# A change to a kernel

A Trainium2 kernel in raw Bass. Each change is traced through the code before it is run; then its result is given, and at the end why.

## The inputs

From the reference program:

~~~python
kernel_name = 'mk_conv_preact_d4_conv_nhwc256_r4_08f536'
~~~

The reference program's inputs, by name, type and shape:

~~~text
x: float32 [8, 16, 16, 64]
L0_conv_weight: float32 [144, 16, 16]
L0_conv_bias: float32 [16, 16]
L0_conv_gamma: float32 [16]
L0_conv_beta: float32 [16]
L0_conv_alpha: float32 [1]
L1_conv_Wq: float32 [64, 64]
L1_conv_Wk: float32 [64, 64]
L1_conv_Wv: float32 [64, 64]
L1_conv_w_lr: float32 [64]
L1_conv_w_forget: float32 [64]
L1_conv_w_eta: float32 [64]
L1_conv_w1_0: float32 [64, 128]
L1_conv_w2_0: float32 [128, 64]
L1_conv_w1_1: float32 [64, 128]
L1_conv_w2_1: float32 [128, 64]
L2_conv_W_qkv: float32 [192, 64]
L3_conv_in_w: float32 [64, 192]
L3_conv_in_b: float32 [192]
L3_conv_out_w: float32 [64, 64]
L3_conv_out_b: float32 [64]
L3_conv_gamma: float32 [64]
L3_conv_beta: float32 [64]
~~~

## The kernel

This version passes the check below. Parts that the changes do not touch are left out, as marked.

~~~python
from contextlib import ExitStack
import numpy as np
import concourse.bass as bass
from concourse import mybir
F32 = mybir.dt.float32
BF16 = mybir.dt.bfloat16
ALU = mybir.AluOpType
ACT = mybir.ActivationFunctionType
AX_X = mybir.AxisListType.X
B, H, W, C = 8, 16, 16, 64
BH, J = 2, 4
HW = H * W
POS = J * HW
NT = 2 * POS
P = 128
E1 = 128
NS = H
# ... lines 18 to 21 left out
BANK = 512
GEPS = 1e-5
# ... lines 24 to 32 left out
CONST_COLS = {}
# ... lines 34 to 41 stand in the diff
NCONST = _const_layout()
# ... lines 43 to 53 left out
def conv_attn_scan_kernel(nc, xs_d, band_d, const_d, param_d, out_d):
    ctx = ExitStack()
    with ctx:
        def sb(name, shape):
            return ctx.enter_context(nc.sbuf_tensor(name, shape, F32))
        sems = {}
        def sem(name):
            if name not in sems:
                sems[name] = ctx.enter_context(nc.semaphore(name))
            return sems[name]
        ps = ctx.enter_context(nc.psum_tensor("ps", [P, 8, BANK], F32))
# ... lines 65 to 67 left out
        def cst(name, rows=P):
            a, b = CONST_COLS[name]
            return const[0:rows, a:b]
        def par(name):
            a, b = PARAM_COLS[name]
            return param[:, a:b]
        ident = cst("ident")
# ... lines 75 to 94 left out
        gst = sb("gst", [P, 4, 256])
# ... lines 96 to 99 left out
        csm = sb("csm", [P, 8, 2])
# ... lines 101 to 107 left out
        nsm = sb("nsm", [P, 8, J])
        kraw = sb("kraw", [P, POS])
        qraw = sb("qraw", [P, POS])
        nrm = sb("nrm", [P, POS])
# ... lines 112 to 118 stand in the diff
        gsum = sb("gsum", [6, J * NS])
        vals = sb("vals", [6, J * NS])
        eta_e = sb("eta_e", [P, NS * 8])
        keep_e = sb("keep_e", [P, NS * 8])
        eta_d = sb("eta_d", [P, NS * J])
        keep_d = sb("keep_d", [P, NS * J])
        lrn = sb("lrn", [P, NS])
        we = mem_cols(3, 8 * C)
        w10 = mem_cols(J * E1)
        wd = mem_cols(3, J * E1)
        qe = mem_cols(3, 8 * C)
        q10 = mem_cols(J * E1)
        tok_lr = mem_cols(4, P)
        tok_raw = mem_cols(4, P)
        dz0_tok = mem_cols(P)
        dh_tok = mem_cols(P)
        mem_cols(BANK + 2 * P)
        zero = sb("zero", [P, BANK])
        zero_bf = zero[:, 0:BANK // 2].bitcast(BF16)
        act_u = sb("act_u", [P, 2, P])
# ... lines 139 to 141 left out
        w11 = wd[:, 1, :]
        z_e = sb("z_e", [P, 2, P])
        z_f = sb("z_f", [P, 2, P])
        z_p = sb("z_p", [P, 2, P])
        z_t0 = sb("z_t0", [P, 2, P])
        h1bd = sb("h1bd", [P, P])
        k_inv = sb("k_inv", [P, 2 * J * BH])
        q_inv = sb("q_inv", [P, 2 * J * BH])
        rbd = sb("rbd", [P, P])
        dhbd = sb("dhbd", [P, P])
        dz1 = sb("dz1", [P, P])
# ... lines 153 to 157 left out
        hf = sb("hf", [P, POS])
# ... lines 159 to 168 left out
        acc = hf
        prod = (prod2[:, 0], prod2[:, 1], uf[:, 0:POS], uf[:, POS:2 * POS])
        def momentum(m, pairs=slice(0, J)):
# ... lines 172 to 178 stand in the diff
        mem_again, att_again, conv_again = carve(arena_mem), carve(arena_att), carve(arena_conv)
        lam = mem_again(B * ROW)
        inp = mem_again(B * ROW)
        sw = mem_again(B * ROW)
        rw = att_again(B * ROW)
# ... lines 184 to 195 left out
        cm = sb("cm", [P, 2 * C])
        bout = sb("bout", [P, C])
        ysq = qt
        yv = sb("yv", [P, 2 * B])
# ... lines 200 to 215 left out
        def _(sp):
            sp.dma_start(xs[:, :, :], xs_d).then_inc(sem("x_in"), 16)
            sp.dma_start(const[:, :], const_d).then_inc(sem("const_in"), 16)
# ... lines 219 to 225 left out
        def _(pool):
# ... lines 227 to 229 left out
            pool.memset(k_all[:, :], 0.0).then_inc(sem("pool_set"), 1)
# ... lines 231 to 278 stand in the diff
                pool.memset(buf[:, :].rearrange("p (n s) -> p n s", s=length + 1)[:, :, 0], 0.0).then_inc(sem("pool_set"), 1)
# ... lines 280 to 286 stand in the diff
                    pool.wait_ge(sem("odd_sum"), n // 2)
                pool.tensor_tensor(prod[0], prod[0], prod[1 + n // 2 % 2], ALU.add).then_inc(sem("odd_sum"), 1)
            pool.wait_ge(sem("pv_ready"), NK + 1)
            pool.tensor_tensor(xc[:, acc_half(0)], acc[:, acc_half(0)], xc[:, acc_half(0)], ALU.add).then_inc(sem("x3_ready"), 1)
# ... lines 291 to 297 stand in the diff
                pool.tensor_tensor(seq_w(inp, 2 * n, 2 * n + 2), bhw(rest)[:, 2 * n:2 * n + 2], bhw(silu)[:, 2 * n:2 * n + 2],
# ... lines 299 to 308 left out
                both_along_h(n)
# ... lines 310 to 318 stand in the diff
        def _(act):
            act.preload_act_table_set("sqrt_and_others")
# ... lines 321 to 326 stand in the diff
                               scale=csm[:, 4, m:m + 1]).then_inc(sem("relu"), 1)
                act.activation(relu_n[:, m, :], ps[:, m, :], ACT.Relu, bias=csm[:, 7, m:m + 1],
                               scale=csm[:, 6, m:m + 1]).then_inc(sem("relu"), 1)
            act.wait_ge(sem("x1_tp"), 1)
            for n in (1, 0):
# ... lines 332 to 337 stand in the diff
            act.wait_ge(sem("kq_done"), 1)
            act.activation(sq[:, :, :], ps[:, 2:4, :], ACT.Square).then_inc(sem("kq_sq"), 1)
            act.preload_act_table_set("sqrt_and_others")
            act.activation(kraw[:, :], psf[:, 2 * BANK:4 * BANK], ACT.Copy).then_inc(sem("kraw"), 1)
            act.wait_ge(sem("kq_sum"), 1)
            act.activation(k_inv[:, :], ps[:, 0, 0:2 * J * BH], ACT.Sqrt).then_inc(sem("kq_norm"), 1)
# ... lines 344 to 347 left out
            for b2 in range(BH):
                act.activation(v_neg[:, :].rearrange("p (t j g w) -> p g t j w", t=NS, j=J, g=BH)[64 * b2:64 * b2 + 64, b2],
                               psf[64 * b2:64 * b2 + 64, 6 * BANK:8 * BANK].rearrange("p (j t w) -> p t j w", j=J, t=NS),
                               ACT.Copy, scale=-1.0).then_inc(sem("v_ready"), 1)
            act.activation(qraw[:, :], psf[:, 4 * BANK:6 * BANK], ACT.Copy).then_inc(sem("qraw"), 1)
            act.wait_ge(sem("kq_sum"), 2)
# ... lines 354 to 361 stand in the diff
                    act.activation(z_sq[:, i, :], ps[:, 4, P * i:P * i + P], ACT.Square).then_inc(sem(squared), 1)
                def tanh(i, out, y, th):
                    act.wait_ge(sem(y), t + 1)
                    act.activation(out, z_y[:, i, :], ACT.Tanh, scale=GS * GC).then_inc(sem(th), 1)
                def turned(bank, m, tp, cp, scale=1.0):
                    act.wait_ge(sem(tp), t + 1)
                    act.activation(we[:, 1, :] if m == 1 else wd[:, m, :], ps[:, bank, :], ACT.Copy, scale=scale).then_inc(sem(cp), 1)
                def evicted(out, bank, col, done, ready):
                    act.wait_ge(sem(done), t + 1)
# ... lines 371 to 392 stand in the diff
                for n in range(4):
                    act.wait_ge(sem("zf_done"), 4 * i + n + 1)
                    act.activation(uf[:, n * BANK:(n + 1) * BANK], ps[:, UP_BANKS[i][n], :], ACT.Gelu_apprx_tanh).then_inc(sem("uf_ready"), 1)
# ... lines 396 to 401 stand in the diff
            dph_scale = float((C // NHD) ** -0.5)
            for half, (first, end) in enumerate(EXP_PARTS):
                act.wait_ge(sem("sub_ready"), half + 1)
                act.activation(ex[:, first * P:end * P], att[:, first:end, :].rearrange("p k n -> p (k n)"), ACT.Exp,
                               scale=dph_scale).then_inc(sem("exp_done"), 1)
            def spread_heads(n, slot):
                if n >= 2:
                    act.wait_ge(sem("att_tp"), n - 1)
                act.activation(attx[n % 2][:, :].rearrange("p (h d) -> p h d", d=C // NHD),
                               psf[:, 6 * BANK + slot * P:6 * BANK + (slot + 1) * P].unsqueeze(2).broadcast_to([P, P, C // NHD]),
                               ACT.Copy).then_inc(sem("attx_ready"), 1)
            for n in range(NK + 1):
# ... lines 414 to 419 stand in the diff
                act.wait_ge(sem("feat_done"), 2 * n + 1)
                act.activation(seq_w(lam, 2 * n, 2 * n + 2), bhw(ps[:, n, :], 2), ACT.Sigmoid, bias=par("scan_b")[:, 0:1])\
# ... lines 422 to 431 left out
            for n in range(4):
                act.wait_ge(sem("inp_ready"), n + 1)
                act.activation(seq_b(inp_b, n), seq_w(inp, 2 * n, 2 * n + 2), ACT.Copy).then_inc(sem("inp_b"), 1)
            for n in range(4):
# ... lines 436 to 445 stand in the diff
            def link(ins):
                linked[0] += 1
                ins.then_inc(sem("dve_link"), 1)
                dve.wait_ge(sem("dve_link"), linked[0])
            dve.wait_ge(sem("gsum0"), 1)
# ... lines 451 to 457 stand in the diff
                return xpad[:, q, :, 1:C + 1].rearrange("p b (g k) -> p b g k", k=2)
# ... lines 459 to 466 stand in the diff
                dve.tensor_tensor(inner(q), inner(q), group_cols(3), ALU.mult).then_inc(sem("xpad_ready"), 1)
            dve.wait_ge(sem("param_in"), 16)
            for m in range(2):
                dve.wait_ge(sem("conv_done"), m + 1)
                link(dve.bn_stats(cstat[:, m, :], ps[:, m, :]))
                link(dve.bn_aggr(cmv[:, m, :], cstat[:, m, :]))
            mean, var = cmv[:, :, 0], cmv[:, :, 1]
            link(dve.tensor_tensor(csum[:, 0, :], mean, par("conv_bias"), ALU.add))
            link(dve.tensor_tensor(csum[:, 1, :], csum[:, 0, :], csum[:, 0, :], ALU.mult))
            dve.tensor_tensor(csum[:, 1, :], csum[:, 1, :], var, ALU.add).then_inc(sem("csum"), 1)
# ... lines 477 to 484 stand in the diff
            link(dve.tensor_tensor(csm[:, 5, :], csm[:, 3, :], par("conv_beta"), ALU.add))
            dve.tensor_scalar(alpha_n[:, :], par("conv_alpha"), -1.0, None, ALU.mult)
            dve.tensor_scalar(csm[:, 6:8, :], csm[:, 4:6, :], -1.0, None, ALU.mult).then_inc(sem("caff"), 1)
# ... lines 488 to 493 left out
            def group_norm(n):
# ... lines 495 to 510 left out
                link(last)
                link(dve.tensor_tensor(nsm[:, 4, :], nmv[:, :, 0], nmv[:, :, 0], ALU.mult))
                dve.tensor_copy(nsm[:, 6, :], nmv[:, :, 0])
                dve.tensor_tensor(nsm[:, 7, :], nsm[:, 4, :], nmv[:, :, 1], ALU.add).then_inc(sem("npart"), 1)
# ... lines 515 to 531 stand in the diff
               .then_inc(sem("vals"), 1)
            dve.wait_ge(sem("kq_norm"), 1)
            link(dve.tensor_scalar(k_inv[:, :], k_inv[:, :], 1e-12, None, ALU.max))
            link(dve.reciprocal(k_inv[:, :], k_inv[:, :]))
            dve.tensor_copy(nrm[:, :].rearrange("p (n c) -> p n c", c=C),
                            k_inv[:, :].unsqueeze(2).broadcast_to([P, 2 * J * BH, C])).then_inc(sem("k_spread"), 1)
# ... lines 538 to 540 left out
            for b2 in range(BH):
                s = slice(64 * b2, 64 * b2 + 64)
                last = dve.tensor_tensor(kbd[:, :].rearrange("p (t j g w) -> p g t j w", t=NS, j=J, g=BH)[s, b2],
# ... lines 544 to 549 stand in the diff
                                ps[:, 6, 128 * i:128 * i + 128].rearrange("p (g j t) -> p g j t", g=BH, j=J))
            for i, buf in ((0, eta_d), (1, keep_d)):
# ... lines 552 to 564 stand in the diff
                dve.tensor_tensor(by_pair(w11 if m == 1 else we[:, m, :]), momentum(m), by_pair(qe[:, m, :]), ALU.add)\
                   .then_inc(sem(new), 1)
            def updated_w10(count):
# ... lines 568 to 606 stand in the diff
            dve.tensor_tensor(qt[:, :], qraw[:, :], psf[:, 4 * BANK:6 * BANK], ALU.mult).then_inc(sem("qt_ready"), 1)
            dve.wait_ge(sem("w20_new"), NS + 1)
            link(dve.tensor_reduce(wms[:, 0, :], we[:, 0, :].rearrange("p (b d) -> p d b", b=8), AX_X, ALU.add))
            dve.tensor_scalar(wme[:, 0, :], wms[:, 0, :], 1.0 / B, None, ALU.mult).then_inc(sem("wm_sum"), 1)
            dve.wait_ge(sem("w21_new"), NS + 1)
            link(dve.tensor_reduce(wms[:, 2, :], we[:, 2, :].rearrange("p (b d) -> p d b", b=8), AX_X, ALU.add))
            dve.tensor_scalar(wme[:, 2, :], wms[:, 2, :], 1.0 / B, None, ALU.mult).then_inc(sem("wm_sum"), 1)
            dve.wait_ge(sem("hf_done"), 1)
            dve.tensor_tensor(hf[:, :], psf[:, 4 * BANK:6 * BANK], qt[:, :], ALU.add).then_inc(sem("hf_ready"), 1)
# ... lines 616 to 620 left out
            dve.tensor_scalar(wout[0:C, :], par("out_w")[0:C, 0:C], par("ln_gamma")[0:C], None, ALU.mult).then_inc(sem("wout"), 1)
# ... lines 622 to 640 left out
            for first, end in EXP_PARTS:
                dve.tensor_tensor(att[:, first:end, :], scores[:, first:end, :],
                                  mx[:, :].unsqueeze(1).broadcast_to([P, end - first, P]), ALU.subtract).then_inc(sem("sub_ready"), 1)
# ... lines 644 to 659 left out
            for n in range(NK):
                times_v(n)
                if n == 1:
                    dve.wait_ge(sem("exp_done"), 2)
                    link(dve.tensor_reduce(rs[:, :], ex.rearrange("p (k n) -> p n k", k=NK), AX_X, ALU.add))
                    dve.reciprocal(rs[:, :], rs[:, :]).then_inc(sem("att_ready"), 1)
# ... lines 666 to 672 left out
            for half in (acc_half(0), acc_half(1)):
                dve.tensor_tensor(acc[:, half], acc[:, half], att_cols_of(NK)[:, half], ALU.mult).then_inc(sem("pv_ready"), 1)
            dve.wait_ge(sem("pv_ready"), NK + 2)
            link(dve.tensor_tensor(xc[:, acc_half(1)], acc[:, acc_half(1)], xc[:, acc_half(1)], ALU.add))
            group_norm(2)
# ... lines 678 to 684 stand in the diff
                              psf[:, 6 * BANK:8 * BANK].rearrange("p (n c) -> p n c", c=C),
                              bout[:, :].unsqueeze(1).broadcast_to([P, 16, C]), ALU.add).then_inc(sem("xrow_ready"), 1)
# ... lines 687 to 714 left out
            for q in range(2):
                for n in (2 * q, 2 * q + 1):
# ... lines 717 to 725 stand in the diff
                dve.tensor_tensor(o, pr, rstd, ALU.mult).then_inc(sem("scaled_out"), 1)
# ... lines 727 to 729 left out
        def _(pe):
# ... lines 731 to 733 left out
            def fill(bank, col, n, times=1):
                for _ in range(times):
                    pe.matmul(ps[:, bank, col:col + n], zero_bf[:, 0:P], zero_bf[:, 0:n], start=True, stop=True, skip_group_check=True)
# ... lines 737 to 748 left out
            pe.wait_ge(sem("const_in"), 16)
# ... lines 750 to 762 left out
            for q in range(2):
                pe.wait_ge(sem("x1_rows"), q + 1)
                for j in range(J):
                    col = 2 * BANK + j * HW + q * P
# ... lines 767 to 776 left out
            def normalised(n, half):
                pe.wait_ge(sem("xn_ready"), n * J + (half + 1) * J // 2)
# ... lines 779 to 788 left out
            project(2, par("wk"), xn).then_inc(sem("kq_done"), 1)
            project(4, par("wq"), xn).then_inc(sem("kq_done"), 1)
# ... lines 791 to 802 left out
            project(6, par("wv"), xn).then_inc(sem("v_done"), 1)
# ... lines 804 to 807 left out
            pe.wait_ge(sem("kq_norm"), 1)
# ... lines 809 to 822 left out
            pe.wait_ge(sem("kq_norm"), 2)
# ... lines 824 to 826 left out
            for j in range(J):
                mm = pe.matmul(ps[:, 6, 384:384 + NS], cst("tok_sel", 6)[:, j * P:(j + 1) * P], vals[:, j * NS:(j + 1) * NS],
                               start=(j == 0), stop=(j == J - 1))
# ... lines 830 to 836 stand in the diff
                            mm = pe.matmul(ps[64 * h:64 * h + 64, bank, col + 32 * j:col + 32 * j + 32],
                                           w[:, P * j + 64 * h:P * j + 64 * h + 64], x[:, 32 * j:32 * j + 32], start=True, stop=True)
                    return mm
                def by_image(bank, col, w, x):
                    for j in range(J):
                        for g in range(BH):
                            n = 32 * j + W * g
# ... lines 844 to 851 stand in the diff
                    for j in range(J):
                        mm = turn(bank, P * j, w[:, P * j:P * j + P])
                    return mm
                def gradient(m, left, right):
                    for j in range(J):
# ... lines 857 to 914 stand in the diff
                    mm = pe.matmul(ps[:, 6, 0:E1], cst("dup64"), w[:, j * E1:(j + 1) * E1], start=(j == 0), stop=(j == J - 1))
                return mm
            mean_of_images(w10).then_inc(sem("wm_tp"), 1)
            pe.wait_ge(sem("q_spread"), 1)
            turn_all(4, hf).then_inc(sem("inv_tp"), 1)
            pe.wait_ge(sem("wm_ready"), 1)
            pe.wait_ge(sem("qt_ready"), 1)
            def up(w, src, i):
                for n in range(4):
                    bh, half = n // 2, n % 2
# ... lines 925 to 928 left out
            def down(w, bank, i):
                for n in range(4):
                    bh, half = n // 2, n % 2
# ... lines 932 to 934 left out
            pe.wait_ge(sem("w11_new"), NS + 1)
            pe.wait_ge(sem("w20_new"), NS + 1)
            pe.wait_ge(sem("w21_new"), NS + 1)
            up(w10m, qt, 0)
            mean_of_images(w11).then_inc(sem("wm_tp"), 1)
# ... lines 940 to 950 left out
            project(2, par("attn_k"), xn, 1).then_inc(sem("aqkv_done"), 1)
            project(0, par("attn_q"), xn).then_inc(sem("aqkv_done"), 1)
            project(4, par("attn_v"), xn).then_inc(sem("aqkv_done"), 1)
# ... lines 954 to 966 left out
            for half, (first, end) in enumerate(EXP_PARTS):
                pe.wait_ge(sem("exp_done"), half + 1)
# ... lines 969 to 985 left out
            for q in range(2):
                for j in range(J):
                    col = 6 * BANK + (q * J + j) * P
# ... lines 989 to 995 left out
            def feature(f, n, bank):
                bh, half = n // 2, n % 2
                pe.matmul(ps[:, bank, :], par("scan_w")[64 * bh:64 * bh + 64, f * P:(f + 1) * P],
                          xn[64 * bh:64 * bh + 64, half * BANK:(half + 1) * BANK], start=True, stop=True).then_inc(sem("feat_done"), 1)
# ... lines 1000 to 1025 left out
            for wc in range(NWC):
                if wc < NWC - 2:
                    pe.wait_ge(sem("pool_sum"), B // 2 + wc + 1)
# ... lines 1029 to 1040 left out
def _constants():
    c = np.zeros((P, NCONST), np.float32)
    def put(name, value):
        a, b = CONST_COLS[name]
        v = np.asarray(value, np.float32).reshape(-1, b - a)
        c[:v.shape[0], a:b] = v
    i = np.arange(P)
    put("ident", np.eye(P))
    put("pair_half", 0.5 * (i[:, None] // 2 == i[None] // 2))
# ... lines 1050 to 1055 stand in the diff
    put("center_t", center.T)
    half = np.zeros((6, 2, BH, 64), np.float32)
    tok = np.zeros((6, J, J, BH, W), np.float32)
    for b2 in range(BH):
# ... lines 1060 to 1063 left out
    put("half_sel", half.reshape(6, -1))
    put("tok_sel", tok.reshape(6, -1))
# ... lines 1066 to 1072 stand in the diff
    put("head_sum", heads.reshape(P, -1))
    return c
def _block_diag(m):
    out = np.zeros((2 * m.shape[0], 2 * m.shape[1]), np.float32)
# ... lines 1077 to 1079 left out
def kernel(x, L0_conv_weight, L0_conv_bias, L0_conv_gamma, L0_conv_beta, L0_conv_alpha, L1_conv_Wq, L1_conv_Wk, L1_conv_Wv,
# ... lines 1081 to 1092 left out
    def put(name, value):
        a, b = PARAM_COLS[name]
        blk[:, a:b] = np.asarray(value).reshape(P, b - a)
    def rows16(v):
        return np.repeat(np.asarray(v).reshape(2, 8), 16, axis=1).T
# ... lines 1098 to 1130 left out
~~~

## The check

Each version is built for the chip and then run in the instruction-level simulator with its race detector on. The run must end, and the outputs must be finite and agree with the reference within bounds. A version can fail by a data race, a semaphore race, a deadlock, NaN or inf, wrong values, a read of memory that it has not written, or a refusal by the build. The simulator fills memory that was never written with NaN and refuses most reads of bytes that still belong to an earlier tile.

## Change 1, to the kernel above

~~~diff
--- before.py
+++ after.py
@@ -34,8 +34,8 @@
 def _const_layout():
     at = 0
     for name, width in (("ident", P), ("pair_half", P), ("sum16", P), ("ones64", P), ("dup64", P),
-                        ("center", C), ("center_t", P), ("half_sel", 2 * P), ("tok_sel", J * P), ("gate_scale", 2),
-                        ("eps", 1), ("neg_half", 1), ("head_sum", 2 * 32)):
+                        ("same_pair", P), ("center", C), ("center_t", P), ("half_sel", 2 * P), ("tok_sel", J * P), ("gate_scale", 2),
+                        ("eps", 1), ("head_sum", 2 * 32)):
         CONST_COLS[name] = (at, at + width)
         at += width
     return at
@@ -112,7 +112,8 @@
         qt = sb("qt", [P, POS])
         k_all = sb("kbd", [P, (NS + 1) * TOK])
         kbd = k_all[:, 0:NS * TOK]
-        k_now = sb("k_now", [P, P])
+        br10 = sb("br10", [P, J * E1])
+        a_lr = sb("a_lr", [P, P])
         v_neg = sb("v_neg", [P, NS * TOK])
         silu_ex = sb("silu_ex", [P, NT])
         gates = sb("gates", [6, POS])
@@ -172,7 +173,7 @@
             return ps[:, pairs, P * m:P * m + P]
         def by_pair(buf):
             return buf.rearrange("p (j n) -> p j n", n=P)
-        th1 = ps[:, 4, P:2 * P]
+        th1 = ps[:, 5, P:2 * P]
         def acc_half(i):
             return slice(i * POS // 2, (i + 1) * POS // 2)
         ROW = W * (H + 1)
@@ -231,48 +232,35 @@
             pool.memset(v_neg[:, :], 0.0).then_inc(sem("pool_set"), 1)
             pool.memset(kpad[:, :, :, :], 0.0).then_inc(sem("pool_set"), 1)
             pool.memset(vpad[:, :, :, :], 0.0).then_inc(sem("pool_set"), 1)
-            def inverse_root(out, var, ready, count, done):
-                pool.wait_ge(sem(ready), count)
-                pool.tensor_tensor(out, var, cst("neg_half").broadcast_to([P, var.shape[1]]), ALU.pow).then_inc(sem(done), 1)
-            pool.wait_ge(sem("const_in"), 16)
-            inverse_root(gst[:, 3, :], gst[:, 2, :], "gvar0", 1, "gstd0")
-            inverse_root(csm[:, 2, :], csm[:, 1, :], "cvar", 1, "cstd")
-            inverse_root(nsm[:, 5, :], nsm[:, 1, :], "nvar", 1, "nstd")
             pool.wait_ge(sem("coef_ready"), 1)
-            pool.sem_inc(sem("pool_past"), 1)
-            with pool.Fori(0, NS) as t:
+            for t in range(NS):
                 def kept_hidden(m, new):
                     pool.wait_ge(sem(new), t + 1)
-                    pool.sem_inc(sem("pool_past"), 1)
                     pool.tensor_tensor(qe[:, m, :].rearrange("p (b d) -> p b d", b=8),
                                        we[:, m, :].rearrange("p (b d) -> p b d", b=8),
-                                       keep_e[:, bass.ts(t, 8)].unsqueeze(2).broadcast_to([P, 8, C]),
+                                       keep_e[:, t * 8:(t + 1) * 8].unsqueeze(2).broadcast_to([P, 8, C]),
                                        ALU.mult).then_inc(sem("kept_" + new), 1)
                 def kept_channels(kept, w, new, count):
                     pool.wait_ge(sem(new), count)
-                    pool.sem_inc(sem("pool_past"), 1)
-                    pool.tensor_tensor(by_pair(kept), by_pair(w), keep_d[:, bass.ts(t, J)].unsqueeze(2).broadcast_to([P, J, E1]),
+                    pool.tensor_tensor(by_pair(kept), by_pair(w), keep_d[:, t * J:(t + 1) * J].unsqueeze(2).broadcast_to([P, J, E1]),
                                        ALU.mult).then_inc(sem("kept_" + new), 1)
                 def slope_factor(i, squared, ready, done):
                     pool.wait_ge(sem(squared), t + 1)
-                    pool.sem_inc(sem("pool_past"), 1)
                     pool.tensor_scalar(z_e[:, i, :], z_sq[:, i, :], 6.0 * GC * GS, 2.0 * GS, ALU.mult, ALU.add).then_inc(sem("pool_link"), 1)
                     pool.wait_ge(sem(ready), t + 1)
                     pool.wait_ge(sem("pool_link"), 5 * t + 2 * i + 1)
                     pool.tensor_tensor(z_f[:, i, :], z_e[:, i, :], act_u[:, i, :], ALU.mult).then_inc(sem("pool_link"), 1)
                     pool.wait_ge(sem("pool_link"), 5 * t + 2 * i + 2)
-                    pool.sem_inc(sem("pool_past"), 1)
                     pool.tensor_scalar(z_g[:, i, :], z_f[:, i, :], 1.0, -1.0, ALU.mult, ALU.add).then_inc(sem(done), 1)
                 slope_factor(0, "z0_sq", "u0_ready", "factor0")
+                kept_hidden(0, "w20_new")
                 slope_factor(1, "z1_sq", "u1_ready", "factor1")
+                kept_channels(q10, w10, "w10_new", t + 1)
                 pool.wait_ge(sem("tanh0"), t + 1)
-                pool.sem_inc(sem("pool_past"), 1)
                 pool.tensor_scalar(z_t0[:, 1, :], z_t0[:, 0, :], 1.0, -1.0, ALU.mult, ALU.add).then_inc(sem("pool_link"), 1)
                 pool.wait_ge(sem("factor0"), t + 1)
                 pool.wait_ge(sem("pool_link"), 5 * t + 5)
                 pool.tensor_tensor(z_p[:, 0, :], z_t0[:, 1, :], z_g[:, 0, :], ALU.mult).then_inc(sem("slope0"), 1)
-                kept_channels(q10, w10, "w10_new", t + 1)
-                kept_hidden(0, "w20_new")
                 kept_channels(qe[:, 1, :], w11, "w11_new", t + 1)
                 kept_hidden(2, "w21_new")
             def separators(buf, length):
@@ -280,7 +268,6 @@
             pool.wait_ge(sem("hf_done"), 2)
             separators(lam, H)
             separators(inp, H)
-            inverse_root(nsm[:, 5, :], nsm[:, 1, :], "nvar", 2, "nstd")
             for n in range(1, NK, 2):
                 pool.wait_ge(sem("pv_ready"), n + 1)
                 if n > 1:
@@ -291,7 +278,6 @@
             pool.wait_ge(sem("pv_ready"), NK + 2)
             separators(lam_b, B)
             separators(inp_b, B)
-            inverse_root(nsm[:, 5, :], nsm[:, 1, :], "nvar", 3, "nstd")
             def scan_input(n):
                 pool.wait_ge(sem("silu"), n + 1)
                 pool.wait_ge(sem("lam_ready"), 2 * n + 2)
@@ -310,9 +296,6 @@
             for wc in range(NWC - 2):
                 pool.wait_ge(sem("scan_b"), wc + 1)
                 pool.tensor_tensor(seqs_b(fb, wc), seqs_b(fb, wc), seqs_b(rb, wc), ALU.add).then_inc(sem("pool_sum"), 1)
-            for q in range(2):
-                half = yv[:, q * B:(q + 1) * B]
-                inverse_root(half, half, "yeps", q + 1, "ystd")
             pool.wait_ge(sem("scaled_out"), 1)
             pool.tensor_tensor(xo[:, 0], xo[:, 0], xrow[:, 0], ALU.add).then_inc(sem("xo_ready"), 1)
         @block.scalar
@@ -321,6 +304,10 @@
             act.wait_ge(sem("x_in"), 16)
             act.activation(sq[:, :, :], xs[:, :, :], ACT.Square).then_inc(sem("sq0"), 1)
             act.wait_ge(sem("const_in"), 16)
+            act.wait_ge(sem("gvar0"), 1)
+            act.activation(gst[:, 3, :], gst[:, 2, :], ACT.Sqrt, bias=cst("eps")).then_inc(sem("gstd0"), 1)
+            act.wait_ge(sem("cvar"), 1)
+            act.activation(csm[:, 2, :], csm[:, 1, :], ACT.Sqrt, bias=cst("eps")).then_inc(sem("cstd"), 1)
             act.wait_ge(sem("caff"), 1)
             for m in range(2):
                 act.activation(relu_p[:, m, :], ps[:, m, :], ACT.Relu, bias=csm[:, 5, m:m + 1],
@@ -332,6 +319,8 @@
                 if n == 0:
                     act.wait_ge(sem("bn_part"), 2)
                 act.activation(xc[:, n * BANK:(n + 1) * BANK], ps[:, 2 + n, :], ACT.Copy).then_inc(sem("x1_ready"), 1)
+            act.wait_ge(sem("nvar"), 1)
+            act.activation(nsm[:, 2, :], nsm[:, 1, :], ACT.Sqrt, bias=cst("eps")).then_inc(sem("nstd"), 1)
             act.preload_act_table_set("gelu_apprx_tanh_and_others")
             act.wait_ge(sem("gate_done"), 1)
             act.activation(gates[:, :], psf[0:6, 0:POS], ACT.Tanh, scale=0.5).then_inc(sem("gate_sig"), 1)
@@ -354,8 +343,9 @@
             act.activation(q_inv[:, :], ps[:, 0, 2 * J * BH:4 * J * BH], ACT.Sqrt).then_inc(sem("kq_norm"), 1)
             act.preload_act_table_set("gelu_apprx_tanh_and_others")
             act.wait_ge(sem("kbd_ready"), 1)
-            act.activation(k_now[:, :], k_all[:, 0:P], ACT.Copy).then_inc(sem("k_now"), 1)
-            with act.Fori(0, NS) as t:
+            act.wait_ge(sem("h_cleared"), 1)
+            act.activation(ps[:, 5, 0:P], k_all[:, 0:P], ACT.Copy).then_inc(sem("k_seed"), 1)
+            for t in range(NS):
                 def hidden(i, done, ready, squared):
                     act.wait_ge(sem(done), t + 1)
                     act.activation(act_u[:, i, :], ps[:, 4, P * i:P * i + P], ACT.Gelu_apprx_tanh).then_inc(sem(ready), 1)
@@ -371,22 +361,23 @@
                     act.activation(out, ps[:, bank, col:col + P], ACT.Copy).then_inc(sem(ready), 1)
                 hidden(0, "z0_done", "u0_ready", "z0_sq")
                 evicted(h1bd[:, :], 5, 0, "h1_ps", "h1_ready")
-                turned(6, 1, "w11_tp", "w11_e")
+                turned(6, 0, "w20_tp", "w20_d", -0.5)
                 hidden(1, "z1_done", "u1_ready", "z1_sq")
                 turned(7, 2, "w21_tp", "w21_d", -0.5)
                 evicted(rbd[:, :], 5, 0, "h2_ps", "r_ready")
                 tanh(1, th1, "y1", "tanh1")
+                turned(6, 1, "w11_tp", "w11_e")
                 tanh(0, z_t0[:, 0, :], "y0", "tanh0")
-                turned(6, 0, "w20_tp", "w20_d", -0.5)
                 act.wait_ge(sem("lr_tp"), t + 1)
                 act.activation(tok_lr[:, :, :], ps[:, 7, :].rearrange("p (s n) -> p s n", s=4), ACT.Copy,
-                               scale=lrn[:, bass.ds(t, 1)]).then_inc(sem("tok_lr"), 1)
-                evicted(dhbd[:, :], 4, 3 * P, "dh1_ps", "dh1_ready")
+                               scale=lrn[:, t:t + 1]).then_inc(sem("tok_lr"), 1)
+                evicted(dhbd[:, :], 5, 0, "dh1_ps", "dh1_ready")
                 act.wait_ge(sem("raw_tp"), t + 1)
                 act.activation(tok_raw[:, 0:3, :], ps[:, 6, 0:3 * P].rearrange("p (s n) -> p s n", s=3), ACT.Copy)\
                    .then_inc(sem("tok_raw"), 1)
                 evicted(dh_tok[:, :], 7, 0, "dh1_tp", "dh_tok")
-                act.activation(k_now[:, :], k_all[:, bass.ds(t * P + P, P)], ACT.Copy).then_inc(sem("k_now"), 1)
+                if t < NS - 1:
+                    act.activation(ps[:, 5, 0:P], k_all[:, (t + 1) * P:(t + 2) * P], ACT.Copy).then_inc(sem("k_seed"), 1)
             act.wait_ge(sem("wm_tp"), 1)
             act.activation(w10m[:, :], ps[:, 6, 0:E1], ACT.Copy, scale=1.0 / B).then_inc(sem("wm_ready"), 1)
             for i in range(2):
@@ -396,6 +387,8 @@
                 if i == 0:
                     act.wait_ge(sem("wm_tp"), 2)
                     act.activation(w11m[:, :], ps[:, 6, 0:E1], ACT.Copy, scale=1.0 / B).then_inc(sem("wm_ready"), 1)
+            act.wait_ge(sem("nvar"), 2)
+            act.activation(nsm[:, 2, :], nsm[:, 1, :], ACT.Sqrt, bias=cst("eps")).then_inc(sem("nstd"), 1)
             act.wait_ge(sem("pool_set"), POOL_SET["kv"])
             act.wait_ge(sem("aqkv_done"), 3)
             act.activation(vpad[:, :, 3:3 + H, 3:3 + W], bhw(psf[:, 4 * BANK:6 * BANK], J), ACT.Copy).then_inc(sem("av_ready"), 1)
@@ -414,6 +407,8 @@
                 if n in (0, 4, 8):
                     act.wait_ge(sem("p_tp"), n // 4 + 1)
                 spread_heads(n, n % 8)
+            act.wait_ge(sem("nvar"), 3)
+            act.activation(nsm[:, 2, :], nsm[:, 1, :], ACT.Sqrt, bias=cst("eps")).then_inc(sem("nstd"), 1)
             act.preload_act_table_set("sigmoid_and_others")
             act.wait_ge(sem("pool_set"), POOL_SET["scan"])
             for n in range(4):
@@ -436,10 +431,18 @@
                 act.wait_ge(sem("feat_done"), 8 + n + 1)
                 act.activation(og[:, n * BANK:(n + 1) * BANK], ps[:, n, :], ACT.Sigmoid, bias=par("scan_b")[:, 2:3])\
                    .then_inc(sem("og_ready"), 1)
+            act.preload_act_table_set("sqrt_and_others")
+            def root(q):
+                act.wait_ge(sem("yvar"), 2 * q + 2)
+                act.activation(yv[:, q * B:(q + 1) * B], yv[:, q * B:(q + 1) * B], ACT.Sqrt, scale=1.0 / C, bias=cst("eps"))\
+                   .then_inc(sem("ystd"), 1)
             for n in range(4):
+                if n == 3:
+                    root(0)
                 act.wait_ge(sem("out_mm"), n + 1)
                 act.activation(ysq[:, n * 4 * C:(n + 1) * 4 * C].rearrange("p (i c) -> p i c", c=C),
                                ps[:, n, :].rearrange("p (i c) -> p i c", c=2 * C)[:, :, 0:C], ACT.Square).then_inc(sem("ysq"), 1)
+            root(1)
         @block.vector
         def _(dve):
             linked = [0]
@@ -451,7 +454,7 @@
             dve.tensor_reduce(gst[:, 0, :], ps[:, 0, :].rearrange("p (g k) -> p g k", k=2), AX_X, ALU.add)
             link(dve.tensor_reduce(gst[:, 1, :], ps[:, 1, :].rearrange("p (g k) -> p g k", k=2), AX_X, ALU.add))
             link(dve.tensor_tensor(gst[:, 2, :], gst[:, 0, :], gst[:, 0, :], ALU.mult))
-            dve.scalar_tensor_tensor(gst[:, 2, :], gst[:, 1, :], GEPS, gst[:, 2, :], ALU.add, ALU.subtract).then_inc(sem("gvar0"), 1)
+            dve.tensor_tensor(gst[:, 2, :], gst[:, 1, :], gst[:, 2, :], ALU.subtract).then_inc(sem("gvar0"), 1)
             def group_cols(row):
                 return gst[:, row, :].rearrange("p (b g) -> p b g", b=B).unsqueeze(3).broadcast_to([P, B, C // 2, 2])
             def inner(q):
@@ -459,8 +462,9 @@
             dve.wait_ge(sem("pool_set"), POOL_SET["xpad"])
             def less_mean(q):
                 return dve.tensor_tensor(inner(q), xs[:, q, :].rearrange("p (b g k) -> p b g k", b=B, k=2), group_cols(0), ALU.subtract)
-            link(less_mean(0))
+            less_mean(0)
             dve.wait_ge(sem("gstd0"), 1)
+            link(dve.reciprocal(gst[:, 3, :], gst[:, 3, :]))
             for q in range(2):
                 if q == 1:
                     link(less_mean(1))
@@ -477,8 +481,9 @@
             dve.wait_ge(sem("cgroup"), 1)
             link(dve.tensor_copy(csm[:, 0:2, :], ps[:, 2, 0:4].rearrange("p (s m) -> p s m", s=2)))
             link(dve.tensor_tensor(csm[:, 3, :], csm[:, 0, :], csm[:, 0, :], ALU.mult))
-            dve.scalar_tensor_tensor(csm[:, 1, :], csm[:, 1, :], GEPS, csm[:, 3, :], ALU.add, ALU.subtract).then_inc(sem("cvar"), 1)
+            dve.tensor_tensor(csm[:, 1, :], csm[:, 1, :], csm[:, 3, :], ALU.subtract).then_inc(sem("cvar"), 1)
             dve.wait_ge(sem("cstd"), 1)
+            link(dve.reciprocal(csm[:, 2, :], csm[:, 2, :]))
             link(dve.tensor_tensor(csm[:, 4, :], csm[:, 2, :], par("conv_gamma"), ALU.mult))
             link(dve.tensor_tensor(csm[:, 3, :], par("conv_bias"), csm[:, 0, :], ALU.subtract))
             link(dve.tensor_tensor(csm[:, 3, :], csm[:, 3, :], csm[:, 4, :], ALU.mult))
@@ -515,17 +520,18 @@
                 dve.wait_ge(sem("ngroup"), n + 1)
                 link(dve.tensor_copy(nsm[:, 0:2, :], ps[:, NORM_BANK[n], 0:2 * J].rearrange("p (s j) -> p s j", s=2)))
                 link(dve.tensor_tensor(nsm[:, 3, :], nsm[:, 0, :], nsm[:, 0, :], ALU.mult))
-                dve.scalar_tensor_tensor(nsm[:, 1, :], nsm[:, 1, :], GEPS, nsm[:, 3, :], ALU.add, ALU.subtract).then_inc(sem("nvar"), 1)
+                dve.tensor_tensor(nsm[:, 1, :], nsm[:, 1, :], nsm[:, 3, :], ALU.subtract).then_inc(sem("nvar"), 1)
                 dve.wait_ge(sem("nstd"), n + 1)
+                link(dve.reciprocal(nsm[:, 5, :], nsm[:, 2, :]))
                 for j in range(J):
                     dve.tensor_scalar(xn[:, j * HW:(j + 1) * HW], xc[:, j * HW:(j + 1) * HW], nsm[:, 0, j:j + 1],
                                       nsm[:, 5, j:j + 1], ALU.subtract, ALU.mult).then_inc(sem("xn_ready"), 1)
             group_norm(0)
-            for n, buf, done in ((0, we[:, 0, :], "w20_new"), (1, qe[:, 2, :], "kept_w21_new")):
-                dve.tensor_copy(buf.rearrange("p (b d) -> p b d", b=8),
+            for n, done in ((0, "kept_w20_new"), (1, "kept_w21_new")):
+                dve.tensor_copy(qe[:, 2 * n, :].rearrange("p (b d) -> p b d", b=8),
                                 par("mats_e")[:, n * C:(n + 1) * C].unsqueeze(1).broadcast_to([P, 8, C])).then_inc(sem(done), 1)
-            dve.tensor_copy(by_pair(w11), par("w1_1").unsqueeze(1).broadcast_to([P, J, E1])).then_inc(sem("w11_new"), 1)
-            dve.tensor_copy(by_pair(w10), par("w1_0").unsqueeze(1).broadcast_to([P, J, E1])).then_inc(sem("w10_new"), 1)
+            dve.tensor_copy(by_pair(qe[:, 1, :]), par("w1_1").unsqueeze(1).broadcast_to([P, J, E1])).then_inc(sem("kept_w11_new"), 1)
+            dve.tensor_copy(by_pair(q10), par("w1_0").unsqueeze(1).broadcast_to([P, J, E1])).then_inc(sem("kept_w10_new"), 1)
             dve.wait_ge(sem("gate_sig"), 1)
             link(dve.tensor_reduce(gsum[:, :], gates[:, :].rearrange("p (n w) -> p n w", w=W), AX_X, ALU.add))
             dve.tensor_scalar(vals[:, :], gsum[:, :], cst("gate_scale", 6)[:, 0:1], cst("gate_scale", 6)[:, 1:2], ALU.mult, ALU.add)\
@@ -544,6 +550,11 @@
                                          kraw[s, :].rearrange("p (j t w) -> p t j w", j=J, t=NS),
                                          psf[s, 2 * BANK:4 * BANK].rearrange("p (j t w) -> p t j w", j=J, t=NS), ALU.mult)
             last.then_inc(sem("kbd_ready"), 1)
+            dve.wait_ge(sem("kq_norm"), 2)
+            link(dve.tensor_scalar(q_inv[:, :], q_inv[:, :], 1e-12, None, ALU.max))
+            link(dve.reciprocal(q_inv[:, :], q_inv[:, :]))
+            dve.tensor_copy(hf[:, :].rearrange("p (n c) -> p n c", c=C),
+                            q_inv[:, :].unsqueeze(2).broadcast_to([P, 2 * J * BH, C])).then_inc(sem("q_spread"), 1)
             dve.wait_ge(sem("coef_ps"), 1)
             for i, buf in ((0, eta_e), (1, keep_e)):
                 dve.tensor_copy(buf[:, :].rearrange("p (t j g) -> p g j t", t=NS, j=J),
@@ -552,13 +563,10 @@
                 dve.tensor_copy(buf[:, :].rearrange("p (t j) -> p j t", t=NS),
                                 ps[:, 6, 256 + 64 * i:320 + 64 * i].rearrange("p (j t) -> p j t", j=J))
             dve.tensor_copy(lrn[:, :], ps[:, 6, 384:384 + NS]).then_inc(sem("coef_ready"), 1)
-            dve.wait_ge(sem("kq_norm"), 2)
-            link(dve.tensor_scalar(q_inv[:, :], q_inv[:, :], 1e-12, None, ALU.max))
-            link(dve.reciprocal(q_inv[:, :], q_inv[:, :]))
-            dve.tensor_copy(hf[:, :].rearrange("p (n c) -> p n c", c=C),
-                            q_inv[:, :].unsqueeze(2).broadcast_to([P, 2 * J * BH, C])).then_inc(sem("q_spread"), 1)
             dve.wait_ge(sem("coef_ready"), 1)
             dve.wait_ge(sem("g21"), 1)
+            for grad in ("g20", "g11", "g10"):
+                dve.sem_inc(sem(grad), 1)
             def updated(m, new, grad, count):
                 dve.wait_ge(sem(grad), count)
                 dve.wait_ge(sem("kept_" + new), count)
@@ -568,39 +576,50 @@
                 dve.wait_ge(sem("g10"), count)
                 dve.wait_ge(sem("kept_w10_new"), count)
                 dve.tensor_tensor(by_pair(w10), momentum(3), by_pair(q10), ALU.add).then_inc(sem("w10_new"), 1)
-            with dve.Fori(0, NS) as t:
+            for t in range(NS):
                 def mom_scale(m):
                     v = momentum(m)
                     if m in ROWS_HIDDEN:
                         v = v.rearrange("p j (g d) -> p j g d", d=C)
-                        eta = eta_e[:, bass.ts(t, 8)].rearrange("p (j g) -> p j g", j=J).unsqueeze(3).broadcast_to([P, J, BH, C])
+                        eta = eta_e[:, t * 8:(t + 1) * 8].rearrange("p (j g) -> p j g", j=J).unsqueeze(3).broadcast_to([P, J, BH, C])
                     else:
-                        eta = eta_d[:, bass.ts(t, J)].unsqueeze(2).broadcast_to([P, J, E1])
-                    dve.tensor_tensor(v, v, eta, ALU.mult).then_inc(sem("scaled"), 1)
+                        eta = eta_d[:, t * J:(t + 1) * J].unsqueeze(2).broadcast_to([P, J, E1])
+                    dve.tensor_tensor(v, v, eta, ALU.mult).then_inc(sem(f"scaled{m}"), 1)
                 def arg(i, squared, y):
                     dve.wait_ge(sem(squared), t + 1)
                     dve.scalar_tensor_tensor(z_y[:, i, :], z_sq[:, i, :], 1.0 / GC, ps[:, 4, P * i:P * i + P], ALU.add, ALU.mult)\
                        .then_inc(sem(y), 1)
+                updated(0, "w20_new", "g20", t + 1)
                 arg(0, "z0_sq", "y0")
+                updated(1, "w11_new", "g11", t + 1)
+                dve.wait_ge(sem("h1_ready"), t + 1)
+                dve.tensor_tensor(ps[:, 5, 0:P], ps[:, 5, 0:P], v_neg[:, t * P:(t + 1) * P], ALU.add).then_inc(sem("v_added"), 1)
                 updated(2, "w21_new", "g21", t + 1)
-                mom_scale(1)
+                updated_w10(t + 1)
                 arg(1, "z1_sq", "y1")
-                mom_scale(2)
+                mom_scale(3)
                 dve.wait_ge(sem("factor1"), t + 1)
                 dve.wait_ge(sem("tanh1"), t + 1)
                 dve.scalar_tensor_tensor(z_p[:, 1, :], th1, -1.0, z_g[:, 1, :], ALU.add, ALU.mult).then_inc(sem("slope1"), 1)
                 dve.wait_ge(sem("slope1"), t + 1)
                 dve.wait_ge(sem("du1_done"), t + 1)
-                dve.scalar_tensor_tensor(dz1[:, :], z_p[:, 1, :], -2.0, ps[:, 5, 2 * P:3 * P], ALU.add, ALU.mult).then_inc(sem("dz1_ready"), 1)
-                mom_scale(3)
+                dve.scalar_tensor_tensor(dz1[:, :], z_p[:, 1, :], -2.0, ps[:, 4, 2 * P:3 * P], ALU.add, ALU.mult).then_inc(sem("dz1_ready"), 1)
+                dve.wait_ge(sem("scaled3"), t + 1)
+                dve.wait_ge(sem("kept_w10_new"), t + 2)
+                dve.tensor_tensor(by_pair(br10[:, :]), momentum(3), by_pair(q10), ALU.add).then_inc(sem("br10"), 1)
                 mom_scale(0)
+                mom_scale(1)
+                mom_scale(2)
                 dve.wait_ge(sem("tok_raw"), t + 1)
                 dve.wait_ge(sem("du0_done"), t + 1)
-                dve.scalar_tensor_tensor(dz0_tok[:, :], tok_raw[:, 2, :], -2.0, ps[:, 5, 3 * P:4 * P], ALU.add, ALU.mult)\
+                dve.scalar_tensor_tensor(dz0_tok[:, :], tok_raw[:, 2, :], -2.0, ps[:, 4, 3 * P:4 * P], ALU.add, ALU.mult)\
                    .then_inc(sem("dz0_ready"), 1)
-                updated_w10(t + 1)
-                updated(0, "w20_new", "g20", t + 1)
-                updated(1, "w11_new", "g11", t + 1)
+                dve.wait_ge(sem("dh_tok"), t + 1)
+                dve.scalar_tensor_tensor(a_lr[:, :], ps[:, 7, P:2 * P], lrn[:, t:t + 1], cst("same_pair"), ALU.mult, ALU.mult)\
+                   .then_inc(sem("gram_lr"), 1)
+            updated(0, "w20_new", "g20", NS + 1)
+            updated(1, "w11_new", "g11", NS + 1)
+            updated_w10(NS + 1)
             updated(2, "w21_new", "g21", NS + 1)
             dve.wait_ge(sem("qraw"), 1)
             dve.wait_ge(sem("inv_tp"), 2)
@@ -678,7 +697,7 @@
             dve.wait_ge(sem("xrow_tp"), 1)
             dve.tensor_scalar(forget_neg[:, :], par("scan_b")[:, 0:1], -1.0, None, ALU.mult)
             dve.tensor_copy(cm[:, 0:C], cst("center"))
-            dve.tensor_scalar(cm[:, C:2 * C], ps[:, 4, 0:C], float(np.sqrt(C)), None, ALU.mult)
+            dve.tensor_copy(cm[:, C:2 * C], ps[:, 4, 0:C])
             dve.tensor_copy(bout[:, :], ps[:, 4, C:2 * C]).then_inc(sem("cm_ready"), 1)
             dve.wait_ge(sem("cm_ready"), 1)
             dve.tensor_tensor(xrow[:, :, :, :].rearrange("p q j (g c) -> p (q j g) c", c=C),
@@ -717,9 +736,8 @@
                     dve.wait_ge(sem("ysq"), n + 1)
                     dve.tensor_reduce(yv[:, 4 * n:4 * n + 4], ysq[:, n * 4 * C:(n + 1) * 4 * C].rearrange("p (i c) -> p i c", c=C),
                                       AX_X, ALU.add).then_inc(sem("yvar"), 1)
-                dve.wait_ge(sem("yvar"), 2 * q + 2)
-                dve.tensor_scalar(yv[:, q * B:(q + 1) * B], yv[:, q * B:(q + 1) * B], C * GEPS, None, ALU.add).then_inc(sem("yeps"), 1)
                 dve.wait_ge(sem("ystd"), q + 1)
+                link(dve.reciprocal(yv[:, q * B:(q + 1) * B], yv[:, q * B:(q + 1) * B]))
                 o = xo[:, q, :, :].rearrange("p j (g c) -> p g j c", g=BH)
                 pr = psf[:, 2 * q * BANK:(2 * q + 2) * BANK].rearrange("p (g j s c) -> p s g j c", g=BH, j=J, s=2)[:, 1]
                 rstd = yv[:, q * B:(q + 1) * B].rearrange("p (g j) -> p g j", g=BH).unsqueeze(3).broadcast_to([P, BH, J, C])
@@ -830,7 +848,17 @@
             mm.then_inc(sem("coef_ps"), 1)
             pe.wait_ge(sem("qraw"), 1)
             pe.wait_ge(sem("pool_set"), POOL_SET["bd"])
-            with pe.Fori(0, NS) as t:
+            pe.matmul(ps[:, 5, 0:P], zero_bf[:, 0:P], zero_bf[:, 0:P], start=True, stop=True).then_inc(sem("h_cleared"), 1)
+            def first_sum(w, x):
+                for j in range(J):
+                    for h in range(2):
+                        mm = pe.matmul(ps[64 * h:64 * h + 64, 4, 32 * j:32 * j + 32], w[:, P * j + 64 * h:P * j + 64 * h + 64],
+                                       x[:, 32 * j:32 * j + 32], start=(j == 0), stop=False, skip_group_check=True)
+                return mm
+            pe.wait_ge(sem("kept_w10_new"), 1)
+            first_sum(q10, k_all[:, 0:P]).then_inc(sem("z0_done"), 1)
+            for t in range(NS):
+                k_now, k_next = k_all[:, t * P:(t + 1) * P], k_all[:, (t + 1) * P:(t + 2) * P]
                 def by_halves(bank, col, w, x):
                     for j in range(J):
                         for h in range(2):
@@ -844,8 +872,6 @@
                             mm = pe.matmul(ps[64 * g:64 * g + 64, bank, col + n:col + n + W], w[:, P * j + 64 * g:P * j + 64 * g + 64],
                                            x[:, n:n + W], start=False, stop=True, skip_group_check=True)
                     return mm
-                def plus(bank, col, x, start):
-                    pe.matmul(ps[:, bank, col:col + P], ident, x, start=start, stop=False, skip_group_check=True)
                 def turn(bank, col, x):
                     return pe.transpose(ps[:, bank, col:col + P], x, ident)
                 def turn_weights(bank, w):
@@ -857,58 +883,66 @@
                         mm = pe.matmul(ps[:, j, P * m:P * m + P], left[32 * j:32 * j + 32, :], right[32 * j:32 * j + 32, :],
                                        start=False, stop=False, skip_group_check=True)
                     return mm
-                pe.wait_ge(sem("k_now"), t + 1)
-                plus(5, 0, k_now[:, :], True)
-                pe.wait_ge(sem("w10_new"), t + 1)
-                by_halves(4, 0, w10, k_now).then_inc(sem("z0_done"), 1)
-                fill(7, 0, BANK)
+                u0_lr, h1_lr, r_lr, k_lr = (tok_lr[:, i, :] for i in range(4))
+                if t:
+                    fill(6, 0, BANK)
+                pe.wait_ge(sem("k_seed"), t + 1)
                 pe.wait_ge(sem("w20_new"), t + 1)
                 pe.wait_ge(sem("u0_ready"), t + 1)
                 by_image(5, 0, we[:, 0, :], act_u[:, 0, :]).then_inc(sem("h1_ps"), 1)
                 pe.wait_ge(sem("coef_ready"), 1)
+                turn_weights(6, we[:, 0, :]).then_inc(sem("w20_tp"), 1)
                 pe.wait_ge(sem("w11_new"), t + 1)
-                turn_weights(6, w11).then_inc(sem("w11_tp"), 1)
                 pe.wait_ge(sem("y0"), t + 1)
                 pe.wait_ge(sem("h1_ready"), t + 1)
                 by_halves(4, P, w11, h1bd).then_inc(sem("z1_done"), 1)
-                plus(5, 0, v_neg[:, bass.ts(t, P)], False)
                 pe.wait_ge(sem("w21_new"), t + 1)
+                if t:
+                    pe.wait_ge(sem("scaled3"), t)
+                    gradient(3, k_lr, dz0_tok).then_inc(sem("g10"), 1)
                 turn_weights(7, we[:, 2, :]).then_inc(sem("w21_tp"), 1)
+                pe.wait_ge(sem("v_added"), t + 1)
                 pe.wait_ge(sem("u1_ready"), t + 1)
                 by_image(5, 0, we[:, 2, :], act_u[:, 1, :]).then_inc(sem("h2_ps"), 1)
-                pe.wait_ge(sem("w11_e"), t + 1)
-                turn_weights(6, we[:, 0, :]).then_inc(sem("w20_tp"), 1)
+                pe.wait_ge(sem("w20_d"), t + 1)
+                turn_weights(6, w11).then_inc(sem("w11_tp"), 1)
+                pe.wait_ge(sem("y1"), t + 1)
                 pe.wait_ge(sem("w21_d"), t + 1)
                 pe.wait_ge(sem("r_ready"), t + 1)
-                by_halves(5, 2 * P, wd[:, 2, :], rbd).then_inc(sem("du1_done"), 1)
-                for n, x in enumerate((act_u[:, 0, :], h1bd, rbd, k_now)):
-                    mm = turn(7, n * P, x[:, :])
+                by_halves(4, 2 * P, wd[:, 2, :], rbd).then_inc(sem("du1_done"), 1)
+                for n, x in enumerate((act_u[:, 0, :], h1bd[:, :], rbd[:, :], k_now)):
+                    mm = turn(7, n * P, x)
                 mm.then_inc(sem("lr_tp"), 1)
-                pe.wait_ge(sem("slope1"), t + 1)
-                plus(4, 3 * P, rbd[:, :], True)
+                pe.wait_ge(sem("w11_e"), t + 1)
                 pe.wait_ge(sem("dz1_ready"), t + 1)
-                by_image(4, 3 * P, we[:, 1, :], dz1).then_inc(sem("dh1_ps"), 1)
-                pe.wait_ge(sem("w20_d"), t + 1)
+                by_image(5, 0, we[:, 1, :], dz1).then_inc(sem("dh1_ps"), 1)
                 turn(6, 0, act_u[:, 1, :])
                 turn(6, P, dz1[:, :])
                 pe.wait_ge(sem("slope0"), t + 1)
                 turn(6, 2 * P, z_p[:, 0, :]).then_inc(sem("raw_tp"), 1)
+                pe.wait_ge(sem("br10"), t + 1)
+                first_sum(br10, k_next)
                 pe.wait_ge(sem("tok_lr"), t + 1)
+                pe.matmul(ps[:, 7, P:2 * P], k_now, k_next, start=True, stop=True)
                 pe.wait_ge(sem("dh1_ready"), t + 1)
                 turn(7, 0, dhbd[:, :]).then_inc(sem("dh1_tp"), 1)
                 for j in range(J):
-                    mm = pe.matmul(ps[32 * j:32 * j + 32, 5, 3 * P:4 * P], dhbd[:, 32 * j:32 * j + 32], wd[:, 0, P * j:P * j + P],
-                                   start=True, stop=True)
+                    mm = pe.matmul(ps[32 * j:32 * j + 32, 4, 3 * P:4 * P], dhbd[:, 32 * j:32 * j + 32], wd[:, 0, P * j:P * j + P],
+                                   start=False, stop=True, skip_group_check=True)
                 mm.then_inc(sem("du0_done"), 1)
-                u0_lr, h1_lr, r_lr, k_lr = (tok_lr[:, i, :] for i in range(4))
                 pe.wait_ge(sem("tok_raw"), t + 1)
-                pe.wait_ge(sem("scaled"), 4 * t + 4)
+                for m in range(3):
+                    pe.wait_ge(sem(f"scaled{m}"), t + 1)
                 gradient(1, h1_lr, tok_raw[:, 1, :]).then_inc(sem("g11"), 1)
                 gradient(2, tok_raw[:, 0, :], r_lr).then_inc(sem("g21"), 1)
                 pe.wait_ge(sem("dh_tok"), t + 1)
+                if t == NS - 1:
+                    pe.wait_ge(sem("dz0_ready"), NS)
+                    gradient(3, k_lr, dz0_tok).then_inc(sem("g10"), 1)
                 gradient(0, u0_lr, dh_tok).then_inc(sem("g20"), 1)
                 pe.wait_ge(sem("dz0_ready"), t + 1)
-                gradient(3, k_lr, dz0_tok).then_inc(sem("g10"), 1)
+                pe.wait_ge(sem("gram_lr"), t + 1)
+                pe.matmul(ps[:, 4, 0:P], dz0_tok[:, :], a_lr[:, :], start=False, stop=True, skip_group_check=True).then_inc(sem("z0_done"), 1)
             pe.wait_ge(sem("w10_new"), NS + 1)
             def mean_of_images(w):
                 for j in range(J):
@@ -1050,6 +1084,7 @@
     put("sum16", (i[:, None] // 16 == i[None] // 16) / 16.0)
     put("ones64", i[:, None] // 64 == i[None] // 64)
     put("dup64", i[:, None] % 64 == i[None] % 64)
+    put("same_pair", i[:, None] // 32 == i[None] // 32)
     ch = 2 * (i // 4) + i % 2
     center = (ch[:, None] == np.arange(C)[None]) - 1.0 / C
     put("center", center)
@@ -1066,7 +1101,6 @@
     one = [(-MAX_LR / W * GRAD_SCALE / 2, -MAX_LR * GRAD_SCALE / 2), (-0.5 / W, 0.5), (0.5 / W, 0.5)]
     put("gate_scale", np.array(one * 2))
     put("eps", np.full((P, 1), GEPS))
-    put("neg_half", np.full((P, 1), -0.5))
     heads = np.zeros((P, 2, 2, 16), np.float32)
     for half in range(2):
         heads[i, half, half, i // 8] = 1
~~~

### Trace

1. The diff in order.
- Constants: `same_pair` (128 columns) in, `neg_half` out.
- SBUF: `k_now` out; `br10` [128, 512] and `a_lr` [128, 128] in.
- `th1` moves from bank 4 to bank 5, columns 128:256.
- Pool: `inverse_root` and `pool_past` go, the loop is unrolled, keeps reordered.
- ACT: Sqrt for five norms, `k_seed` into bank 5, w20/w11 turns swapped, `root(q)`.
- DVE: variance without eps, reciprocals, initial weights into the `kept` buffers, q part before coef, `sem_inc` on g20/g11/g10, `v_added`, `br10`, `gram_lr`, semaphores `scaled0..3`, updates at the head of the trip.
- PE: `h_cleared`, `first_sum`, deferred `gradient(3)`, du1 and du0 in bank 4, dh1 in bank 5, gram in bank 7, a closing bank 4 matmul.

2. Norms. Sqrt takes `bias=cst("eps")`, [P,1]; the first use follows ACT's `const_in` wait. `link(less_mean(0))` loses its link. Is `inner(0)` stale at the multiply? `link(dve.reciprocal(gst[:, 3, :], ...))` is a later DVE instruction and its completion is awaited; the skill's VectorE page says one intervening DVE op removes the hazard. Closed. For nvar 2 and 3 Sqrt follows Gelu and Exp without a preload; the Trainium skill's ScalarE page says a back-end pass puts a load before each activation that needs one.

3. Output norm. Before: (sum + C·eps)^-0.5 with the columns `cm[:, C:2 * C]` times sqrt(C). Now 1/sqrt(sum/C + eps), columns unscaled: equal. `root(0)` waits yvar 2, made after ysq 1 and 2, both earlier on ACT. `root(1)` waits 4, after all four squares. No cycle appears in the printed lines.

4. Initial weights. `kept_w20_new`, `kept_w11_new`, `kept_w10_new`, `kept_w21_new` each become 1 by DVE. Trip 0: `updated(0, ..., 1)` waits g20 >= 1 (DVE's `sem_inc`) and kept >= 1, reads momentum guarded by `g21` >= 1, and makes w20_new 1. Pool then makes kept 2; trip 1 needs g20 2 = DVE 1 + PE trip 0. After trip 15 the tail waits 17 = 1 + 16. On g10 the two engines' increments are chained, since PE's first g10 follows w21_new 2.

5. Written bits of bank 4. `first_sum` starts at j=0 for each half, clearing the whole bank on two quadrants; j=1..3 find clear bits on new columns and overwrite. du0, `start=False` at 384:512, finds clear bits, because first_sum is the last start in that bank before it, and overwrites. The closing matmul on 0:128 finds set bits and adds. The next trip's z1 `start=True` clears bits only after y0, when z0 is consumed.

6. Bank 5 bits. `h_cleared` sets the bits on columns 0:128. ACT then writes k; no start follows in that bank during the loop. by_image adds h1, DVE adds v_neg after `h1_ready`, PE waits `v_added` and adds h2, then dh1 onto r. The old code's `plus(4, 3 * P, rbd)` sum is the same. The next `k_seed` comes after `evicted(dhbd)` on ACT; it is skipped at t=15, with no waiter.

7. Algebra of z0. The next w10 is scaled momentum + q10 + k_lr^T dz0_tok per j. br10 carries the first two. The last gives dz0_tok^T (k_lr k_next), and `a_lr` is k_now^T k_next times `lrn` per token row, masked by i//32, which are the j blocks. Correct. At t=15 `k_next` is the 17th block, zeroed by the memset of all `k_all`.

8. First read of k. Does `first_sum(q10, k_all[:, 0:P])` follow the kbd writes? Printed PE waits here are kq_norm 2, qraw, `POOL_SET["bd"]` and kept_w10_new 1; none names kbd_ready. Lines 824 to 826 are left out. Momentum lives in banks 0 to 3 and DVE reads banks 2 and 3 for kbd, so the initial zeroing there, signalled by g21 before the loop, must already be held behind kbd; the deciding line is unseen and no fault follows from the printed ones.

9. Collisions in banks 0 to 3. Could deferred `gradient(3)` meet DVE? At trip t PE waits w21_new t+1, so updates 0, 1 and 2 are done; DVE's next access, `updated_w10(t + 1)`, waits g10 t+1, that gradient itself. Gradients 1, 2, 0 wait scaled0..2, and PE waited br10 before. DVE returns only at g20, the last of the three; at t=15 gradient 3 also comes before gradient 0. No overlap.

10. Banks 4, 5, 7. du1 waits y1, after ACT's z1 reads and DVE's arg. first_sum waits dz1_ready and br10. The closing matmul waits dz0_ready. DVE reads th1 before dz1_ready, and PE writes bank 5 after it. Gram in bank 7 waits tok_lr; DVE reads it after `dh_tok`, so ACT has left that bank; PE waits gram_lr before the next trip. Bank 6: fill at t>0 follows tok_raw; the w11 turn waits w20_d; raw turns wait w11_e.

11. Reuse in SBUF. Deferred gradient reads tok_lr and dz0_tok of t-1; ACT overwrites tok_lr after lr_tp t, later on PE, and DVE overwrites dz0_tok after du0_done. q10: Pool's first overwrite follows w10_new 1, after h1_ready 1, after PE's first_sum. br10 is rewritten after du1_done of the next trip.

12. Deadlock. Trip t: PE h1, w20 turn; DVE arg0, w11, v add; ACT h1, w20_d, hidden 1; PE z1, g10, w21 turn, h2, w11 turn, du1; Pool factor1, then q10 (w10_new t+1) giving kept t+2 for br10, then tanh0 and slope0. ACT gives w11_e and tanh0 before lr_tp. Each waits only on earlier work. pool_link remains 5 per trip in the same order.

13. Operands: gram has one PSUM tensor, `lrn` [P,1] and an SBUF mask; v add, br10 and k_seed are fp32. SBUF growth is about 2.5 KiB a partition; the total cannot be formed from what is printed.

14. Forecast: no fault met. The riskiest access is the deferred gradient(3) beside DVE in banks 0 to 3, closed by `pe.wait_ge(sem("w21_new"), t + 1)` and DVE's wait on `g10`. The residual doubt is the unseen kbd wait.

Verdict before the run: it passes the check (chance of passing: 80 in 100).

### Result

The version passed the check. It also gave the right result on a Trainium2 chip.

## Why change 1 passed

A near version failed with a data race:

~~~text
PsumBankConflict: PSUM bank conflict (core 0): DVE READ(ps) and the earlier PE WRITE(ps) both use PSUM bank 6, partitions 0-31, and nothing orders them: the earlier instruction is PE instruction #152 and engine DVE is only synchronized with PE instructions through #142.
Prior Instruction I-2281 :  PE Matmult out=[dt.float32@ps_set+3072:[[4096, 128], [1, 512]]] in=[dt.bfloat16@zero_set:[[1024, 128], [1, 512]], dt.bfloat16@zero_set:[[1024, 128], [1, 128]]] start_tensor_calc=True stop_tensor_calc=True tile_size=(128, 128) tile_position=(0, 0) 
[cut]
~~~

From that version to this one:

~~~diff
--- before.py
+++ after.py
@@ -885,5 +885,6 @@
                     return mm
                 u0_lr, h1_lr, r_lr, k_lr = (tok_lr[:, i, :] for i in range(4))
-                fill(6, 0, BANK)
+                if t:
+                    fill(6, 0, BANK)
                 pe.wait_ge(sem("k_seed"), t + 1)
                 pe.wait_ge(sem("w20_new"), t + 1)
~~~

The weak spot is bank 6 at the first trip. Before the loop DVE copies the coefficients out of it, ending with `dve.tensor_copy(lrn[:, :], ps[:, 6, 384:384 + NS]).then_inc(sem("coef_ready"), 1)`. PE has no wait on that semaphore until after the first `by_image`.

With `if t:`, trip 0 skips `fill(6, 0, BANK)`, so the first loop write to bank 6 is `turn_weights(6, we[:, 0, :])`, behind `pe.wait_ge(sem("coef_ready"), 1)`. On later trips the fill follows the previous trip's `pe.wait_ge(sem("tok_raw"), t + 1)`, after ACT's last read of the bank.

The near version filled on trip 0 too. The message names a bf16 zero matmul at offset 3072 = 6 × 512, 512 columns wide, against a DVE read of bank 6. The DVE read is likely one of the coefficient copies. DVE knew PE only through #142; `h_cleared` is one matmul and `first_sum` eight, so the fill being #152 fits #142 as the `coef_ps` matmul (likely).

The kernel before the change used `fill(7, 0, BANK)` and first turned weights into bank 6 after the same `coef_ready` wait. The rule comes from the message and the skill's PSUM page: two engines on one bank and quadrant must be ordered, whatever columns they touch.

The trace in hindsight. Step 10 came nearest the decisive place: "fill at t>0 follows tok_raw" is correct, but it did not set the skipped trip 0 against DVE's coefficient reads or name the `coef_ready` wait, so the real risk was closed only in part. Step 14 named the deferred `gradient(3)` as the riskiest access instead; its two waits do hold. Step 8 rested on left-out lines for the order between the `kbd` writes and `first_sum`; the passing run's race detector reported no race there. Step 13 left the SBUF total open, and the build accepted it.

To carry over. When a loop-top PSUM write moves to another bank, check the first trip separately: find who last read that bank before the loop, and whether the wait on that reader stands before the write or only after it.
